# A change to a kernel

A Trainium2 kernel in raw Bass. Each change is traced through the code before it is run; then its result is given, and at the end why.

## The inputs

From the reference program:

~~~python
kernel_name = 'mk_conv_attn_hybrid_d2_conv_nchw96_f8f633'
~~~

The reference program's inputs, by name, type and shape:

~~~text
x: float32 [8, 96, 64, 64]
L0_conv_ln1_g: float32 [96]
L0_conv_ln1_b: float32 [96]
L0_conv_skip_scale: float32 [96]
L0_conv_ln2_g: float32 [96]
L0_conv_ln2_b: float32 [96]
L0_conv_skip_scale2: float32 [96]
L0_conv_in_proj_w: float32 [384, 96]
L0_conv_conv2d_w: float32 [192, 1, 3, 3]
L0_conv_conv2d_b: float32 [192]
L0_conv_x_proj_w: float32 [4, 38, 192]
L0_conv_dt_projs_w: float32 [4, 192, 6]
L0_conv_dt_projs_b: float32 [4, 192]
L0_conv_A_logs: float32 [768, 16]
L0_conv_Ds: float32 [768]
L0_conv_out_norm_g: float32 [192]
L0_conv_out_norm_b: float32 [192]
L0_conv_out_proj_w: float32 [96, 192]
L0_conv_cab_w1: float32 [32, 96, 3, 3]
L0_conv_cab_b1: float32 [32]
L0_conv_cab_w2: float32 [96, 32, 3, 3]
L0_conv_cab_b2: float32 [96]
L0_conv_ca_w1: float32 [3, 96, 1, 1]
L0_conv_ca_b1: float32 [3]
L0_conv_ca_w2: float32 [96, 3, 1, 1]
L0_conv_ca_b2: float32 [96]
L1_attn_Wqkv: float32 [96, 288]
L1_attn_bqkv: float32 [288]
L1_attn_Wff: float32 [96, 96]
L1_attn_bff: float32 [96]
L1_ffn_W1: float32 [384, 96]
L1_ffn_b1: float32 [384]
L1_ffn_W2: float32 [96, 384]
L1_ffn_b2: float32 [96]
~~~

## The kernel

This version passes the check below. Parts that the changes do not touch are left out, as marked.

~~~python
import concourse.bass as bass
# ... lines 2 to 7 stand in the diff
F8 = mybir.dt.float8e5
ALU = mybir.AluOpType
ACT = mybir.ActivationFunctionType
AX_X = mybir.AxisListType.X
NB, C, H, W = 8, 96, 64, 64
L = H * W
DI = 2 * C
DA = 128
DR = DI - DA
NS = 16
RANK = 6
# ... lines 19 to 23 left out
GROUPS = 32
# ... lines 25 to 30 left out
CH = 512
NCH = L // CH
RPC = CH // W
SC = 1024
NSC = L // SC
PAD = W + 2
PE_TAPS = 5
HH = H // 2
POOL_ROWS = HH // 4
OWN_ROWS = HH // 4
SLOTS = 2
# ... lines 42 to 58 stand in the diff
FIRST = 2
STORES = 4
LN_EXP_SET, SOFTPLUS_SET = 6, 24
def column_map():
    at, cols = 0, {}
# ... lines 64 to 75 left out
    at, cols = 0, {}
# ... lines 77 to 80 left out
def setup_columns():
    at, cols = 0, {}
    for name, shape in (("conv_w", (9,)), ("a_log", (6, NS)), ("ds", (2, NDIR)), ("dt_w", (8, 128)), ("sel", (2, NS)), ("w1_t", (HID,)), ("w2_t", (MT, C))):
        cols[name] = (at, shape)
# ... lines 85 to 90 stand in the diff
    x3_col, post_col = pcols["w_x3"][0], pcols["cab1"][0]
    scols, n_scols = setup_columns()
    place = [(nc.sbuf_base + 31) // 32 * 32]
    def put(name, shape, dt):
        size = int(np.prod(shape[1:])) * (4 if dt == F32 else 2 if dt in (BF16, F16) else 1)
        t = nc.alloc_sbuf_tensor_at(name, shape, dt, offset=place[0])
        place[0] += (size + 31) // 32 * 32
        return t
# ... lines 99 to 101 left out
    sel = put("sel", [XR3, NS, 2 * 128], BF16)
# ... lines 103 to 107 left out
    w2_q = put("w2_q", [128, MT, C], F8)
    b1_q8 = put("b1_q8", [128, MT], F8)
    b2_q8 = put("b2_q8", [C, 1], F8)
# ... lines 111 to 118 stand in the diff
    def at(name, shape, dt, offset):
        return nc.alloc_sbuf_tensor_at(name, shape, dt, offset=base + offset)
    KB16 = L * 4
    B0 = 6 * KB16
    PADB = (PAD * PAD * 4 + 31) // 32 * 32
    B1, B2, C0 = B0 + PADB, B0 + 2 * PADB, B0 + 3 * PADB
    def big(name, slot, parts=128):
        return at(name, [parts, L], F32, slot)
    def col(name, p=128, i=None):
        first, shape = cols[name]
        ap = wt[0:p, first:first + int(np.prod(shape))]
        if len(shape) == 2:
            ap = ap.rearrange("p (a b) -> p a b", a=shape[0])
        if len(shape) == 3:
            ap = ap.rearrange("p (a b c) -> p a b c", a=shape[0], b=shape[1])
        return ap if i is None else ap[:, i:i + 1]
    def phase_col(t, name, p=128):
        first, shape = pcols[name]
# ... lines 137 to 143 left out
    def scol(t, name, p=128):
        first, shape = scols[name]
# ... lines 146 to 148 left out
    x_nat = big("x_nat", C0 + 512, C)
# ... lines 150 to 153 left out
    rs1 = big("rs1", 5 * KB16, C)
    pad_a = at("pad_a", [128, PAD, PAD], F32, B0)
    pad_r = at("pad_r", [128, HH + 2, PAD], F32, B1)
# ... lines 157 to 162 stand in the diff
    ur = big("ur", KB16)
    parts = at("parts", [XR3, NDIR, L], BF16, 2 * KB16)
    HALF = KB16 // 2
# ... lines 166 to 171 left out
    hi, mid, low = ([at(f"{n}{i}", [PIECE, L], BF16, o) for i, o in enumerate(where)]
                    for n, where in (("hi", (B1, 4 * KB16)), ("mid", (B1 + HALF, 4 * KB16 + HALF)),
                                     ("low", (C0 + 512 + 4096, 5 * KB16))))
    ya = big("ya", 4 * KB16)
    yr = big("yr", 5 * KB16)
    y5 = big("y5", 0)
    KB4 = SC * 4
    scan_place = iter(range(B0, B0 + 64 * KB4, KB4))
# ... lines 180 to 188 stand in the diff
    rs = big("rs", 3 * KB16)
    gate_a2 = big("gate_a2", B0)
    gate_r2 = big("gate_r2", B1, DR)
# ... lines 192 to 224 left out
    with ExitStack() as ctx:
        ps2 = [ctx.enter_context(nc.psum_tensor(f"ps{i}", [128, SC], F32)) for i in range(4)]
# ... lines 227 to 243 left out
        S = {n: ctx.enter_context(nc.semaphore(n)) for n in names}
# ... lines 245 to 249 left out
        def load_tok(sp, b, tok_in):
            for g in range(GROUPS):
                sp.dma_start(x_tok[:, g, :], xt[b * GROUPS + g]).then_inc(tok_in, 16)
# ... lines 253 to 272 left out
        def group_second(dve):
# ... lines 274 to 277 left out
            dve.scalar_tensor_tensor(gn_work[:, 67:68], gn_work[:, 66:67], gn_work[:, 66:67], gn_work[:, 65:66],
                                     ALU.mult, ALU.add).then_inc(S["gn_dve"], 1)
# ... lines 280 to 296 left out
        with nc.Block() as block:
            @block.sync
            def _(sp):
                sp.dma_start(wt[:, :], weights).then_inc(S["w_loaded"], 16)
                sp.dma_start(setup[:, :], setup_weights).then_inc(S["w_loaded"], 16)
                sp.dma_start(w_x3_sb[:, :], phase_weights[:, x3_col:post_col]).then_inc(S["w_loaded"], 16)
                sp.dma_start(w_x3_up[DR:128, :], phase_weights[0:DR, x3_col:post_col]).then_inc(S["w_loaded"], 16)
# ... lines 304 to 309 stand in the diff
                ln_exp_tables(act)
                group_root(act)
                nc.scalar.activation(a_neg[:, :, :], scol(setup, "a_log"), ACT.Exp).then_inc(S["setup_act"], 1)
            @block.vector
            def _(dve):
                dve.wait_ge(S["w_loaded"], 80 + 16 * GROUPS)
# ... lines 316 to 325 left out
                src = scol(setup, "dt_w", XR3)
                nc.vector.tensor_copy(dt_w[:, 0, :, :], src).then_inc(S["setup_dve"], 1)
                dve.wait_ge(S["setup_dve"], 1)
                nc.vector.tensor_tensor(dt_r[:, :, :], src, dt_w[:, 0, :, :], ALU.subtract).then_inc(S["setup_dve"], 1)
                dve.wait_ge(S["setup_dve"], 2)
                nc.vector.tensor_copy(dt_w[:, 1, :, :], dt_r[:, :, :]).then_inc(S["setup_dve"], 1)
                dve.wait_ge(S["setup_dve"], 3)
                nc.vector.tensor_tensor(dt_w[:, 2, :, :], dt_r[:, :, :], dt_w[:, 1, :, :], ALU.subtract)
                nc.vector.tensor_reduce(d_sum[:, :], scol(setup, "ds"), AX_X, ALU.add).then_inc(S["setup_dve"], 1)
                dve.wait_ge(S["setup_dve"], 4)
                for i in range(2):
                    nc.vector.tensor_scalar(d_diag[:, i, :], col("ident"), d_sum[:, i:i + 1], None, ALU.mult)
                nc.vector.tensor_copy(w1_q[:, :], scol(setup, "w1_t", C), saturate=False)
                nc.vector.tensor_copy(w2_q[:, :, :], scol(setup, "w2_t"), saturate=False)
                nc.vector.tensor_copy(b1_q8[:, :], col("b1"), saturate=False).then_inc(S["setup_dve"], 1)
                nc.vector.tensor_copy(b2_q8[:, :], col("b2", C), saturate=False).then_inc(S["setup_dve"], 1)
                dve.wait_ge(S["setup_dve"], 6)
# ... lines 343 to 345 left out
                nc.vector.tensor_scalar(a_neg[:, :, :], a_neg[:, :, :], -1.0, None, ALU.mult)
                dve.wait_ge(S["setup_pool"], 1)
                w3, w3_up = phase_col(w_x3_sb, "w_x3"), phase_col(w_x3_up, "w_x3")
                for g in range(2):
                    for order in range(2):
                        places = ((w3, order, order, 0, 128), (w3, 2 + order, 2, DR * order, DR * order + DR))
                        for from_, i, src, lo_p, hi_p in places + (((w3_up, 4, 2, DR, 128),) if order == 0 else ()):
# ... lines 353 to 360 stand in the diff
                group_mean(pe)
                group_rows(pe)
            @block.gpsimd
            def _(pool):
                pool.memset(w_xp[:, :, :], 0.0).then_inc(S["setup_pool"], 1)
# ... lines 366 to 386 left out
        def ln_sum(pe, j, src, ready, bank, freed, done):
            pe.wait_ge(ready, j + 1)
            wait_free(pe, freed, j)
            pe.matmul(bank[0:C, :], col("ones_c", C), src[0:C, sl(j)], start=True, stop=True).then_inc(done, 1)
        def ln_center(dve, j, src, bank, mean_mm, cen, centered):
            dve.wait_ge(mean_mm, j + 1)
            dve.tensor_tensor(cen[:, sl(j)], src[0:C, sl(j)], bank[0:C, :], ALU.subtract).then_inc(centered, 1)
# ... lines 394 to 401 left out
        def ln_unit(dve, j, cen, root, rooted, unit, done):
            dve.wait_ge(rooted, j + 1)
            dve.tensor_tensor(unit[0:C, sl(j)], cen[:, sl(j)], root[:, sl(j)], ALU.mult).then_inc(done, 1)
        def prep_a(img):
            bank = dict(zip(("turn0", "turn1", "mean", "za", "var", "halo", "xi", "mix"), sum(ps, [])))
            with nc.Block() as block:
                @block.sync
                def _(sp):
                    for to, from_, count in ((0, 0, 128 + DR), (128 + DR, 384, DR), (128 + 2 * DR, 128, DR),
# ... lines 411 to 416 stand in the diff
                def _(pool):
                    pool.memset(pad_a[:, :, :], 0.0).then_inc(S["pads_zero"], 1)
                    pool.memset(pad_r[:, :, :], 0.0).then_inc(S["pads_zero"], 1)
                    for t in range(PE_TAPS):
                        pool.tensor_tensor(conv_diag[:, t, :], col("ident"), conv_w[:, t:t + 1].broadcast_to([128, 128]),
                                           ALU.mult)
# ... lines 423 to 474 left out
                def _(pe):
                    w_in = w_in_sb[0:C, :]
                    def turn(j):
                        wait_free(pe, S["gn_scaled"], j, 2)
                        for q in range(4):
                            mm = pe.transpose(bank[f"turn{j % 2}"][0:C, q * 128:(q + 1) * 128], x_tok[:, 4 * j + q, :],
                                              col("ident"))
# ... lines 482 to 488 stand in the diff
                        pe.matmul(bank["xi"], w_in[:, 0:128], cen1[:, sl(j)], start=True, stop=True)\
                          .then_inc(S["xi_mm"], 1)
# ... lines 491 to 519 left out
        def prep_b():
# ... lines 521 to 524 left out
            with nc.Block() as block:
                @block.sync
                def _(sp):
# ... lines 528 to 543 left out
                    for g in range(2):
                        for kind in range(2):
                            to_rows(sp, 0, 0, g, kind).then_inc(S["bc_stored"], 16)
# ... lines 547 to 555 left out
                    for g in range(2):
                        for kind in range(2):
                            to_rows(sp, 1, 0, g, kind).then_inc(S["bc_stored"], 16)
# ... lines 559 to 562 left out
                def _(pool):
                    def tap_times(t):
                        tap = pad_r[:, t // 3:t // 3 + POOL_ROWS, t % 3:t % 3 + W]
                        pool.tensor_scalar(rc(conv_tap[:, t % 2, :] if t else conv_acc[:, 0:CH]), tap,
                                           col("conv_wr")[:, t:t + 1], None, ALU.mult).then_inc(S["conv_p"], 1)
# ... lines 568 to 582 left out
                def _(pe):
                    for i in range(NCH // SLOTS):
                        wait_free(pe, S["u_ready"], i, len(conv_ring))
                        for s in range(SLOTS):
                            j = i * SLOTS + s
                            for t in range(PE_TAPS):
                                mm = pe.matmul(conv_bank(i)[:, s * CH:(s + 1) * CH], conv_diag[:, t, :],
                                               pad_a[:, rows(j, t // 3), t % 3:t % 3 + W],
                                               start=(t == 0), stop=(t == PE_TAPS - 1))
                        mm.then_inc(S["conv_mm"], 1)
# ... lines 593 to 624 left out
                def _(act):
# ... lines 626 to 629 left out
                    def gates(j):
# ... lines 631 to 633 left out
                        last.then_inc(S["gates_ready"], 1)
                    def ur_out(src, first, count):
                        bias = col("conv_b", 128, 1)
                        act.activation(ur_rows[:, first * W:(first + count) * W], src, ACT.Silu, bias=bias)
                        turned = ur_cols[:, :, :].rearrange("p w h -> p h w")[:, first:first + count, :]
# ... lines 639 to 674 left out
                def _(dve):
                    def r_tap(t, before=0):
                        if before:
                            acc, first, last = rc(conv_acc[:, CH:SC]), POOL_ROWS, POOL_ROWS + OWN_ROWS
                        else:
                            acc, first, last = rc(ps2[2][:, :]), POOL_ROWS + OWN_ROWS, HH
                        tap = pad_r[:, first + t // 3:last + t // 3, t % 3:t % 3 + W]
                        weight = col("conv_wr")[:, t:t + 1]
                        if t == 0:
                            dve.tensor_scalar(acc, tap, weight, None, ALU.mult).then_inc(S["conv_r"], 1)
                        else:
                            dve.wait_ge(S["conv_r"], before + t)
                            dve.scalar_tensor_tensor(acc, tap, weight, acc, ALU.mult, ALU.add)\
                               .then_inc(S["conv_r"], 1)
                    def a_taps(i):
                        acc = rc(conv_bank(i)[:, :])
                        for k, t in enumerate(range(PE_TAPS, 9)):
                            first = i * SLOTS * RPC + t // 3
# ... lines 693 to 727 left out
        def scan():
            pb, pc, py = ps2[0:2], ps2[2], ps2[3]
            def chunk_at(T, c):
                return c if T < 3 else NSC - 1 - c
# ... lines 732 to 739 left out
            def part_cols(at, k, q, own=slice(0, XR3)):
                return parts[own, k, span(at * SC + q * CH, CH)]
            def each_chunk(body):
                for g in range(6 * NSC):
                    body(g // NSC, g % NSC, ((g - 1) // NSC, (g - 1) % NSC) if g > 0 else None,
# ... lines 745 to 764 stand in the diff
                    def spread_row(T, at, kind, n, dst, landed):
                        if T % 3 < 2:
                            sp.dma_start(dst, bc_dram[2 * (T // 3) + kind, T % 3, n:n + 1, span(at * SC, SC)]
                                         .broadcast_to([128, SC])).then_inc(S[landed], 16)
                        else:
                            for h in range(2):
                                sp.dma_start(dst[DR * h:DR * h + DR, :],
                                             bc_dram[2 * (T // 3) + kind, h, n:n + 1, span(at * SC, SC)]
                                             .broadcast_to([DR, SC])).then_inc(S[landed], 16)
                    def steps(T, c, previous, following):
                        g = c + T * NSC
                        at = chunk_at(T, c)
                        if T == 0 and following[0] == 1:
                            sp.wait_ge(S["bc_stored"], 12 * 16)
                        for n in range(NS):
                            if g * NS + n < LATE // 2:
                                late(2 * n)
# ... lines 782 to 792 stand in the diff
                        else:
# ... lines 794 to 804 stand in the diff
                    pe.sem_inc(S["summed"], CREDIT)
                    def spread(T, at, bank, n):
                        first = (0, 128, 64)[T % 3]
                        own = slice(0, 3 * NS) if T == 0 else slice(0, XR3)
                        for q in range(2):
                            mm = pe.matmul(bank[:, q * CH:(q + 1) * CH], sel[own, n, first:first + 128],
                                           part_cols(at, 2 * (T // 3), q, own), start=True, stop=True)
                        return mm
                    def pre_dt(T, at):
                        ways = [(2 * (T // 3) + T % 3,) * 2] if T % 3 < 2 else \
                            [(2 * (T // 3) + h, 4 + 2 * (T // 3) + h) for h in range(2)]
                        own = slice(6 * NS, XR3) if T == 0 else slice(0, XR3)
                        for q in range(2):
                            for i, (k, w) in enumerate(ways):
                                for p in range(3):
                                    mm = pe.matmul(pc[:, q * CH:(q + 1) * CH], dt_w[own, p, w, :],
                                                   part_cols(at, k, q, own), start=(i == 0 and p == 0),
                                                   stop=(i == len(ways) - 1 and p == 2))
                        mm.then_inc(S["pre_mm"], 1)
                    def turn_b(T, at, g):
                        pe.wait_ge(S["delta_ready"], g + 1)
                        own = slice(0, 3 * NS) if T == 0 else slice(0, XR3)
# ... lines 827 to 835 stand in the diff
                        for j in range(BLOCKS):
                            mm = pe.transpose(pc[:, j * 128:(j + 1) * 128], du[:, g % 2, j * 128:(j + 1) * 128],
# ... lines 838 to 846 stand in the diff
                            pe.wait_ge(S["y_taken"], g + CREDIT)
                        pe.wait_ge(S["weighted"], g * NS + n + 1 + CREDIT)
                        for q in range(2):
                            mm = pe.matmul(py[:, q * CH:(q + 1) * CH], col("ident"),
                                           state[:, slot(g, n), q * CH:(q + 1) * CH],
                                           start=(n == 0), stop=False)
                        mm.then_inc(S["summed"], 1)
                        if n == NS - 1:
                            add_y(g // NSC, chunk_at(g // NSC, g % NSC)).then_inc(S["y_summed"], 1)
                    def add_y(T, at):
                        old = (ua, None, ur, ya, None, yr)[T]
                        for q in range(2):
                            o = py[:, q * CH:(q + 1) * CH]
                            if T % 3 == 1:
                                by_col = ya[:, :].rearrange("p (h w) -> p w h", w=W)[:, rows(2 * at + q), :]
                                mm = pe.matmul(rc(o), col("ident"), by_col, start=False, stop=True)
                            else:
                                mm = pe.matmul(o, d_diag[:, T // 2, :] if T in (0, 2) else col("ident"),
                                               old[:, sl(2 * at + q)], start=False, stop=True)
                        return mm
                    def steps(T, c, previous, following):
# ... lines 868 to 876 stand in the diff
                            for m in SUMS_AT[n]:
                                if n >= OWN_FROM:
                                    add_up(g, m)
                                elif previous:
                                    add_up(g - 1, m)
                            if n == PRE_AT and following:
                                next_at = chunk_at(*following)
# ... lines 884 to 898 left out
                def _(act):
                    for q in ("carried", "y_taken"):
                        act.sem_inc(S[q], CREDIT)
                    def take_y(T, at, g):
# ... lines 903 to 906 left out
                        if T == 5:
                            act.copy(y5[0:DR, span(at * SC, SC)], py[0:DR, :])
                            by_row = y5[DR:128, :].rearrange("p (h w) -> p h w", w=W)
                            last = act.copy(by_row[:, :, span(at * (SC // H), SC // H)],
                                            py[DR:128, :].rearrange("p (w h) -> p h w", h=H))
                        else:
                            last = act.copy(chunk(yr if T == 2 else ya, T, at), like(py[:, :], T))
                        last.then_inc(S["y_taken"], 1)
                    def carry_on(T, g, n):
                        last = SC - 1 if T < 3 else 0
                        act.wait_ge(S["scanned"], g * NS + n + 1 + CREDIT)
                        act.copy(carry[:, n:n + 1], state[:, slot(g, n), last:last + 1]).then_inc(S["carried"], 1)
                    def softplus(T, g):
                        tables(act, SOFTPLUS_SET)
                        act.wait_ge(S["pre_mm"], g + 1)
                        act.activation(pc[:, :], pc[:, :], ACT.Softplus, bias=col("dt_b", 128, T))\
                           .then_inc(S["delta_made"], 1)
                        ln_exp_tables(act)
                    def delta_out(g):
                        act.wait_ge(S["du_ready"], g + 1)
# ... lines 927 to 965 stand in the diff
                            if following:
                                if n == SOFTPLUS_AT:
                                    softplus(following[0], g + 1)
                                if n == DELTA_AT:
                                    delta_out(g + 1)
                                if n == BT_OUT_AT:
# ... lines 972 to 984 stand in the diff
                                carry_on(previous[0], g - 1, NS - 1)
                    softplus(0, 0)
# ... lines 987 to 990 left out
                    carry_on(5, 6 * NSC - 1, NS - 1)
                    take_y(5, 0, 6 * NSC - 1)
                @block.vector
                def _(dve):
                    dve.sem_inc(S["scanned"], CREDIT)
                    def u_of(T, at):
# ... lines 997 to 1003 stand in the diff
                           .then_inc(S["du_ready"], 1)
                    def steps(T, c, previous, following):
                        g = c + T * NSC
                        after = (following[0], chunk_at(*following)) if following else None
# ... lines 1008 to 1026 stand in the diff
                            dve.wait_ge(S["decayed"], g * NS + n + 1)
                            if g * NS + n >= RING:
                                dve.wait_ge(S["summed"], g * NS + n - RING + 1 + CREDIT)
                            if not fresh:
                                dve.wait_ge(S["carried"], (g - 1) * NS + n + 1 + CREDIT)
                            dve.tensor_tensor_scan(state[:, slot(g, n), way], rate, what,
                                                   0.0 if fresh else carry[:, n:n + 1], ALU.mult, ALU.add)\
                               .then_inc(S["scanned"], 1)
                    dve.wait_ge(S["delta_made"], 1)
                    dve.tensor_tensor(du[:, 0, :], pc[:, :], u_of(0, 0), ALU.mult).then_inc(S["du_ready"], 1)
                    each_chunk(steps)
                @block.gpsimd
# ... lines 1039 to 1057 stand in the diff
                                               ALU.mult).then_inc(S["weighted"], 1)
                    each_chunk(steps)
        def post(img, b):
            bank = dict(zip(("yr0", "on_mean0", "on_var", "out", "ln2_mean", "ln2_var", "yr1", "on_mean1"),
                            sum(ps, [])))
            bank.update(cab1_0=ps[3][0], cab1_1=ps[3][1])
            bank.update(zip(("sum0", "sum1", "cab2_0", "cab2_1", "ca1", "ca2"), sum(ps, [])))
            bank.update(zip(("t1_mean", "t1_var", "kv0", "kv1", "kvt", "m", "f"), sum(ps, [])))
            bank.update(zip(("attn", "t2_mean", "t2_var", "y", "h0", "h1", "h2"), sum(ps, [])))
            with nc.Block() as block:
                @block.sync
                def _(sp):
                    for part, here in ((slice(0, FIRST * CH), "back_first"), (slice(FIRST * CH, L), "back_in")):
                        sp.dma_start(gate_a2[:, part], gate_dram[0:DA, part]).then_inc(S[here], 16)
                        sp.dma_start(gate_r2[:, part], gate_dram[DA:DI, part]).then_inc(S[here], 16)
                        sp.dma_start(gn_2[:, part], gn_dram[:, part]).then_inc(S[here], 16)
# ... lines 1074 to 1077 left out
                    following = (b + 1) % NB
# ... lines 1079 to 1082 left out
                    for i in range(STORES):
                        sp.wait_ge(S["y_ready"], NCH // STORES * (i + 1))
                        part = slice(i * L // STORES, (i + 1) * L // STORES)
# ... lines 1086 to 1088 left out
                    sp.wait_ge(S["x_tok_in"], 16 * GROUPS)
                @block.tensor
                def _(pe):
# ... lines 1092 to 1112 left out
                    def cab1(j):
# ... lines 1114 to 1119 left out
                        for t in range(3):
                            mm = pe.matmul(bank[f"cab1_{j % 2}"][0:C, :], phase_col(post_w, "cab1", C)[:, t, :],
                                           cpad[:, rows(j, t), :], start=(t == 0), stop=(t == 2))
                        mm.then_inc(S["cab1_mm"], 1)
# ... lines 1124 to 1130 left out
                    def cab2(j):
# ... lines 1132 to 1136 left out
                        for t in range(3):
                            mm = pe.matmul(bank[f"cab2_{j % 2}"][0:C, :], phase_col(post_w, "cab2", C)[:, t, :],
                                           hs[:, rows(j, t), :], start=(t == 0), stop=(t == 2))
                        mm.then_inc(S["cab2_mm"], 1)
# ... lines 1141 to 1148 left out
                    def pooled_mean():
                        pe.wait_ge(S["pooled"], NCH + 5)
                        pe.wait_ge(S["ln2_log"], NCH)
                        for t, sums in enumerate((17, 16, 18)):
                            mm = pe.matmul(bank["ca1"][0:C, 0:1], phase_col(post_w, "cab2", C)[:, t, :],
                                           small[0:C, sums:sums + 1], start=(t == 0), stop=(t == 2))
                        mm.then_inc(S["pool_mm"], 1)
                    def kv_proj(j):
# ... lines 1157 to 1160 left out
                        for i in (2 * j, 2 * j + 1):
# ... lines 1162 to 1167 left out
                            mm.then_inc(S["kv_mm"], 1)
                    def kv_sum(j):
# ... lines 1170 to 1173 left out
                        if j == NCH - 1:
                            mm.then_inc(S["kvt_mm"], 1)
# ... lines 1176 to 1458 left out
    def put(name, value, p0=0):
        t, (first, shape) = (wt, cols[name]) if name in cols else (wp, pcols[name]) if name in pcols else \
            (ws, scols[name])
        value = _np.asarray(value)
        t[p0:p0 + value.shape[0], first:first + int(_np.prod(shape))] = value.reshape(value.shape[0], -1)
# ... lines 1464 to 1481 left out
        half = slice(DR * (k % 2), DR * (k % 2) + DR)
        T, TR = 3 * (k // 2) + k % 2, 3 * (k // 2) + 2
# ... lines 1484 to 1536 left out
    part = _np.where(row < 6 * NS, row // NS % 3, (row - 6 * NS) // RANK)
# ... lines 1538 to 1561 left out
~~~

## The check

Each version is built for the chip and then run in the instruction-level simulator with its race detector on. The run must end, and the outputs must be finite and agree with the reference within bounds. A version can fail by a data race, a semaphore race, a deadlock, NaN or inf, wrong values, a read of memory that it has not written, or a refusal by the build. The simulator fills memory that was never written with NaN and refuses most reads of bytes that still belong to an earlier tile.

## Change 1, to the kernel above

~~~diff
--- before.py
+++ after.py
@@ -2,6 +2,7 @@
 import numpy as np
 from concourse import mybir
 from contextlib import ExitStack
+from itertools import accumulate
 F32 = mybir.dt.float32
 BF16 = mybir.dt.bfloat16
 F16 = mybir.dt.float16
@@ -42,17 +43,18 @@
 CREDIT = 4
 RING = 7
 CRING = 4
-BRING = 1
 SUMS_AT = ((11,), (12,), (13,), (14,), (15,), (), (0,), (1,), (2,), (3,), (4,), (5,), (6, 7), (8,), (9,), (10,))
 OWN_FROM = 6
-B_AHEAD = 4
-POOLED = (3, 7, 11, 15)
-TURNED = slice(1, 16, 4)
-TURNS = tuple(range(1, 16, 4))
-NP = len(POOLED)
+B_AHEAD = 3
+BY_DVE, BY_POOL, TURNED = "dbt"
+MADE = ("dtdtbtdtdtbtdtdb", "dtdtbtdtdtbtdtdb", "dtbdtdbtddtbdtbd")
+TURNS = (slice(1, 15, 2), slice(1, 15, 2), slice(1, 15, 3))
+TURN_AT = ({1: (12, 13), 3: (14, 15), 5: (1, 3), 7: (4, 5), 9: (5, 6), 11: (7, 8), 13: (9, 10)},) * 2 + \
+    ({1: (12, 13), 4: (14, 15), 7: (1, 3), 10: (4, 5), 13: (8, 9)},)
 BLOCKS = 8
-PRE_AT, SOFTPLUS_AT, DU_AT, DELTA_AT = 1, 2, 5, 7
-BT_AT, BT_OUT_AT, DUT_AT, DUT_OUT_AT = 8, 10, 11, 13
+TRING = 2
+PRE_AT, SOFTPLUS_AT, DU_AT, DELTA_AT = 1, 2, 4, 7
+BT_AT, BT_OUT_AT, DUT_AT, DUT_OUT_AT = 8, 9, 10, 11
 Y_AT = 6
 CAB1_AT, SUM_AT, CAB2_AT, CA_AT, X2_AT = 8, 12, 18, 22, 25
 GN_AT = 17
@@ -85,6 +87,7 @@
         at += int(np.prod(shape))
     return cols, at
 def build(nc, x, weights, phase_weights, setup_weights, out, gate_dram, gn_dram):
+    xp_dram = nc.dram_tensor("xp", (128, 5 * 128), F32, kind="Internal").ap()
     bc_dram = nc.dram_tensor("bc", (NDIR, 2, NS, L), F32, kind="Internal").ap()
     cols, n_cols = column_map()
     pcols, n_pcols = phase_columns()
@@ -111,8 +114,7 @@
     b1_q = put("b1_q", [128, MT], F32)
     b2_q = put("b2_q", [C, 1], F32)
     carry = put("carry", [128, NS], F32)
-    w_xp = put("w_xp", [128, 5, 128], F32)
-    b_t = put("b_t", [128, 2, BLOCKS, 2 * len(TURNS)], F32)
+    b_t = put("b_t", [128, 2, BLOCKS, 10], F32)
     gn_scale = put("gn_scale", [C, GROUPS], F32)
     gn_shift = put("gn_shift", [C, GROUPS], F32)
     base = place[0]
@@ -157,6 +159,7 @@
     gate_a = big("gate_a", B2)
     gate_r = at("gate_r", [128, L // 2], F32, 4 * KB16)
     gn_work = at("gn_work", [C, 352], F32, C0 + 512 + 23552)
+    w_xp = at("w_xp", [128, 5, 128], F32, C0 + 512 + 25088)
     conv_diag = at("conv_diag", [128, PE_TAPS, 128], F32, C0 + 512 + 20480)
     rest = at("rest", [PIECE, SLOTS, CH], F32, C0 + 512)
     ua = big("ua", 0)
@@ -180,9 +183,11 @@
     def scan_buf(name, ring=None):
         first = [next(scan_place) for _ in range(ring or 1)][0]
         return at(name, [128, SC] if ring is None else [128, ring, SC], F32, first)
-    delta, du, decay, state, c_sb, b_sb, dbu = (scan_buf(n, r) for n, r in (
-        ("delta", 2), ("du", 2), ("decay", 2), ("state", RING), ("c_sb", CRING), ("b_sb", BRING), ("dbu", BRING)))
-    du_t, dbu_t = (at(n, [128, BLOCKS, 128], F32, next(scan_place)) for n in ("du_t", "dbu_t"))
+    delta, du, decay, state, c_sb = (scan_buf(n, r) for n, r in (
+        ("delta", 2), ("du", 2), ("decay", 2), ("state", RING), ("c_sb", CRING)))
+    b_sb, dbu = map(scan_buf, ("b_sb", "dbu"))
+    du_t, dbu_t0, dbu_t1 = (at(n, [128, BLOCKS, 128], F32, next(scan_place)) for n in ("du_t", "dbu_t0", "dbu_t1"))
+    dbu_t = (dbu_t0, dbu_t1)
     yrc = big("yrc", 5 * KB16, DR)
     sqa = big("sqa", KB16)
     sqr = big("sqr", 2 * KB16, DR)
@@ -304,6 +309,9 @@
                 load_nat(sp, 0, S["w_loaded"])
                 load_tok(sp, 0, S["w_loaded"])
                 sp.wait_ge(S["w_loaded"], 80 + 16 * GROUPS)
+                sp.wait_ge(S["setup_dve"], 7)
+                sp.dma_start(xp_dram, w_xp[:, :, :].rearrange("p i c -> p (i c)")).then_inc(S["w_loaded"], 16)
+                sp.wait_ge(S["w_loaded"], 96 + 16 * GROUPS)
             @block.scalar
             def _(act):
                 act.wait_ge(S["w_loaded"], 80 + 16 * GROUPS)
@@ -353,8 +361,9 @@
                             for to, st, first, count in ((NS * g, 2 * g, 3 * NS * order, NS),
                                                          (C_ROW + NS * g, 2 * g + 1, 3 * NS * order, NS),
                                                          (DT0 + RANK * g, 2 * g + order, 6 * NS, RANK)):
-                                nc.vector.tensor_copy(w_xp[lo_p:hi_p, i, to:to + count],
-                                                      from_[lo_p:hi_p, st, src, first:first + count])
+                                last = nc.vector.tensor_copy(w_xp[lo_p:hi_p, i, to:to + count],
+                                                             from_[lo_p:hi_p, st, src, first:first + count])
+                last.then_inc(S["setup_dve"], 1)
             @block.tensor
             def _(pe):
                 pe.wait_ge(S["w_loaded"], 80 + 16 * GROUPS)
@@ -411,6 +420,7 @@
                                              (128 + 3 * DR, 256, 128)):
                         sp.dma_start(w_in_sb[:, to:to + count], phase_weights[:, from_:from_ + count])\
                           .then_inc(S["w_in_loaded"], 16)
+                    sp.dma_start(w_xp[:, :, :].rearrange("p i c -> p (i c)"), xp_dram).then_inc(S["w_in_loaded"], 16)
                     sp.wait_ge(S["gn_ready"], NCH)
                     sp.dma_start(gn_dram, gn_t[:, :]).then_inc(S["gn_stored"], 16)
                 @block.gpsimd
@@ -482,7 +492,7 @@
                         mm.then_inc(S["x_turned"], 1)
                     def in_proj(j):
                         if j == 0:
-                            pe.wait_ge(S["w_in_loaded"], 64)
+                            pe.wait_ge(S["w_in_loaded"], 80)
                         pe.wait_ge(S["ln1_ready"], j + 1)
                         low, up = w_in[:, 128:256], w_in[:, 128 + DR:256 + DR]
                         wait_free(pe, S["xi_out"], j)
@@ -745,20 +755,23 @@
                          ((g + 1) // NSC, (g + 1) % NSC) if g + 1 < 6 * NSC else None)
             def slot(g, n):
                 return (g * NS + n) % RING
-            def is_turned(g, n):
-                return n in TURNS and (g, n) != (0, 1)
-            def turns(g, n):
-                return sum(is_turned(h, m) for h in range(g + 1) for m in TURNS if (h, m) <= (g, n))
-            def products(g, n):
-                return g * NS + n + 1 - turns(g, n) - g * NP - sum(m in POOLED for m in range(n + 1))
+            def made(g, n):
+                return BY_DVE if (g, n) == (0, 1) else MADE[g // NSC % 3][n]
+            order_of = [(g, n) for g in range(6 * NSC) for n in range(NS)]
+            counts = {how: list(accumulate((made(g, n) == how for g, n in order_of), initial=0))
+                      for how in (BY_DVE, BY_POOL, TURNED)}
+            def so_far(how, g, n):
+                return counts[how][g * NS + n + 1]
+            def turned_columns(T):
+                return MADE[T % 3].count(TURNED) * len(orders(T))
             def orders(T):
                 return (0,) if T % 3 == 0 else (1,) if T % 3 == 1 else (0, 1)
             def c_landed(T, c, n):
                 before = sum(32 if t % 3 == 2 else 16 for t in range(T)) * (NSC * NS // CRING)
                 return (c * (NS // CRING) + (n // CRING + 1)) * (32 if T % 3 == 2 else 16) + before
-            def b_landed(T, c, i):
-                before = sum(32 if t % 3 == 2 else 16 for t in range(T)) * (NSC * NP // BRING)
-                return (c * (NP // BRING) + (i // BRING + 1)) * (32 if T % 3 == 2 else 16) + before
+            def b_landed(g, n):
+                return sum((32 if h // NSC % 3 == 2 else 16) for h, m in order_of[:g * NS + n + 1]
+                           if made(h, m) == BY_POOL)
             with nc.Block() as block:
                 @block.sync
                 def _(sp):
@@ -782,11 +795,10 @@
                                 late(2 * n + 1)
                             sp.wait_ge(S["weighted"], g * NS + n - CRING + 1 + CREDIT)
                             spread_row(T, at, 1, n, c_sb[:, n % CRING, :], f"c_in_{n % CRING}")
-                            if n + B_AHEAD in POOLED:
-                                spread_b(T, at, g, POOLED.index(n + B_AHEAD))
-                            if n + B_AHEAD - NS in POOLED and following:
-                                spread_b(following[0], chunk_at(*following), g + 1,
-                                         POOLED.index(n + B_AHEAD - NS))
+                            if n + B_AHEAD < NS:
+                                spread_b(T, at, g, n + B_AHEAD)
+                            elif following:
+                                spread_b(following[0], chunk_at(*following), g + 1, n + B_AHEAD - NS)
                     def late(i):
                         if i < 4:
                             to_rows(sp, 1, 1, i // 2, i % 2).then_inc(S["bc_stored"], 16)
@@ -794,11 +806,12 @@
                             p = (i - 4) // 4
                             which = to_parts if i % 2 == 0 else to_parts_dt
                             which(sp, 1, p, i // 2 % 2, (hi, mid, low)[p]).then_inc(S["parts_in"], 16)
-                    def spread_b(T, at, g, i):
-                        sp.wait_ge(S["dbu_pooled"], g * NP + i - BRING + 1 + CREDIT)
-                        spread_row(T, at, 0, POOLED[i], b_sb[:, i % BRING, :], f"b_in_{i % BRING}")
-                    for i in range(sum(m < B_AHEAD for m in POOLED)):
-                        spread_b(0, 0, 0, i)
+                    def spread_b(T, at, g, n):
+                        if made(g, n) == BY_POOL:
+                            sp.wait_ge(S["dbu_pooled"], so_far(BY_POOL, g, n) - 1 + CREDIT)
+                            spread_row(T, at, 0, n, b_sb[:, :], "b_in_0")
+                    for n in range(B_AHEAD):
+                        spread_b(0, 0, 0, n)
                     each_chunk(steps)
                 @block.tensor
                 def _(pe):
@@ -827,9 +840,9 @@
                         first, count = orders(T)[0] * 128, len(orders(T))
                         for j in range(BLOCKS):
                             block_cols = parts[own, 2 * (T // 3), span(at * SC + j * 128, 128)]
-                            out_ = pc[:, 8 * j:8 * j + len(TURNS) * count].rearrange("p (i o) -> p i o", o=count)
-                            mm = pe.matmul(out_, block_cols, sel[own, TURNED, first:first + 128 * count:128],
-                                           start=True, stop=True)
+                            states = sel[own, TURNS[T % 3], first:first + 128 * count:128]
+                            out_ = pc[:, 16 * j:16 * j + turned_columns(T)].rearrange("p (i o) -> p i o", o=count)
+                            mm = pe.matmul(out_, block_cols, states, start=True, stop=True)
                         mm.then_inc(S["bt_mm"], 1)
                     def turn_du(g):
                         pe.wait_ge(S["bt_out"], g + 1)
@@ -838,9 +851,10 @@
                                               col("ident"))
                         mm.then_inc(S["dut_mm"], 1)
                     def turn_back(g, n):
-                        pe.wait_ge(S["dbut_made"], turns(g, n))
+                        pe.wait_ge(S["dbut_made"], so_far(TURNED, g, n))
+                        src = dbu_t[so_far(TURNED, g, n) % TRING]
                         for j in range(BLOCKS):
-                            mm = pe.transpose(pb[n % 2][:, j * 128:(j + 1) * 128], dbu_t[:, j, :], col("ident"))
+                            mm = pe.transpose(pb[n % 2][:, j * 128:(j + 1) * 128], src[:, j, :], col("ident"))
                         mm.then_inc(S["turned"], 1)
                     def add_up(g, n):
                         if n == 0:
@@ -868,9 +882,9 @@
                         g = c + T * NSC
                         at = chunk_at(T, c)
                         for n in range(NS):
-                            if n not in POOLED:
+                            if made(g, n) != BY_POOL:
                                 pe.wait_ge(S["scanned"], g * NS + n - 1 + CREDIT)
-                                if is_turned(g, n):
+                                if made(g, n) == TURNED:
                                     turn_back(g, n)
                                 else:
                                     spread(T, at, pb[n % 2], n).then_inc(S["b_mm"], 1)
@@ -927,39 +941,46 @@
                         act.wait_ge(S["decayed"], max(g - 1, 0) * NS)
                         act.copy(delta[:, g % 2, :], pc[:, :]).then_inc(S["delta_ready"], 1)
                     def b_out(T, g):
-                        count = len(TURNS) * len(orders(T))
+                        count = turned_columns(T)
                         act.wait_ge(S["bt_mm"], g + 1)
                         act.copy(b_t[:, g % 2, :, 0:count],
-                                 pc[:, 0:8 * BLOCKS].rearrange("p (j i) -> p j i", i=8)[:, :, 0:count])\
+                                 pc[:, 0:16 * BLOCKS].rearrange("p (j i) -> p j i", i=16)[:, :, 0:count])\
                            .then_inc(S["bt_out"], 1)
                     def du_out(g):
                         act.wait_ge(S["dut_mm"], g + 1)
                         if g > 0:
-                            act.wait_ge(S["dbut_made"], turns(g - 1, NS - 1))
+                            act.wait_ge(S["dbut_made"], so_far(TURNED, g - 1, NS - 1))
                         act.copy(du_t[:, :, :], pc[:, :].rearrange("p (j d) -> p j d", d=128))\
                            .then_inc(S["dut_out"], 1)
                     def times_b(T, g, n, half):
+                        turn = so_far(TURNED, g, n)
                         if half == 0:
                             act.wait_ge(S["bt_out"], g + 1)
                             act.wait_ge(S["dut_out"], g + 1)
-                            if turns(g, n) > 1:
-                                act.wait_ge(S["turned"], turns(g, n) - 1)
-                        wide = 128 // len(orders(T))
+                            if turn > TRING:
+                                act.wait_ge(S["turned"], turn - TRING)
+                        count = len(orders(T))
+                        wide = 128 // count
                         for j in range(half * BLOCKS // 2, (half + 1) * BLOCKS // 2):
-                            for o in range(len(orders(T))):
-                                i = TURNS.index(n) * len(orders(T)) + o
-                                last = act.activation(dbu_t[:, j, o * wide:(o + 1) * wide],
-                                                      du_t[:, j, o * wide:(o + 1) * wide], ACT.Copy,
+                            for o in range(count):
+                                i = MADE[T % 3][:n].count(TURNED) * count + o
+                                part = slice(o * wide, (o + 1) * wide)
+                                last = act.activation(dbu_t[turn % TRING][:, j, part], du_t[:, j, part], ACT.Copy,
                                                       scale=b_t[:, g % 2, j, i:i + 1])
                         if half == 1:
                             last.then_inc(S["dbut_made"], 1)
+                    def turned_products(T, g, at_step, early):
+                        for n, halves in TURN_AT[T % 3].items():
+                            for half, when in enumerate(halves):
+                                if when == at_step and (n < when) == early and made(g, n) == TURNED:
+                                    times_b(T, g, n, half)
                     def steps(T, c, previous, following):
                         g = c + T * NSC
                         for n in range(NS):
                             if n == 0:
                                 act.wait_ge(S["delta_ready"], g + 1)
                             act.wait_ge(S["scanned"], g * NS + n - 1 + CREDIT)
-                            act.activation(pb[n % 2][:, :] if n in POOLED else decay[:, n % 2, :], delta[:, g % 2, :],
+                            act.activation(pb[n % 2][:, :] if made(g, n) == BY_POOL else decay[:, n % 2, :], delta[:, g % 2, :],
                                            ACT.Exp, scale=a_neg[:, T, n:n + 1]).then_inc(S["decayed"], 1)
                             if n == Y_AT and previous:
                                 take_y(previous[0], chunk_at(*previous), g - 1)
@@ -972,13 +993,8 @@
                                     b_out(following[0], g + 1)
                                 if n == DUT_OUT_AT:
                                     du_out(g + 1)
-                                if n == NS - 1:
-                                    times_b(following[0], g + 1, TURNS[0], 0)
-                            if n == 0 and is_turned(g, TURNS[0]):
-                                times_b(T, g, TURNS[0], 1)
-                            for half in range(2):
-                                if n + 2 - half in TURNS[1:]:
-                                    times_b(T, g, n + 2 - half, half)
+                                turned_products(following[0], g + 1, n, True)
+                            turned_products(T, g, n, False)
                             if n > 0:
                                 carry_on(T, g, n - 1)
                             elif previous:
@@ -997,7 +1013,8 @@
                         return chunk(ur if T % 3 == 2 else ua, T, at)
                     def next_du(T, at, g):
                         dve.wait_ge(S["delta_made"], g + 1)
-                        dve.wait_ge(S["dbu_pooled"], (g - 1) * NP + CREDIT)
+                        if g > 1:
+                            dve.wait_ge(S["dbu_pooled"], so_far(BY_POOL, g - 2, NS - 1) + CREDIT)
                         if g > 1:
                             dve.wait_ge(S["dut_mm"], g - 1)
                         dve.tensor_tensor(like(du[:, g % 2, :], T), like(pc[:, :], T), u_of(T, at), ALU.mult)\
@@ -1008,19 +1025,19 @@
                         way = slice(None, None, 1 if T < 3 else -1)
                         fresh = c == 0
                         for n in range(NS):
-                            if n in POOLED:
-                                dve.wait_ge(S["dbu_pooled"], g * NP + POOLED.index(n) + 1 + CREDIT)
-                                rate, what = pb[n % 2][:, way], dbu[:, POOLED.index(n) % BRING, way]
-                            elif is_turned(g, n):
-                                dve.wait_ge(S["turned"], turns(g, n))
+                            if made(g, n) == BY_POOL:
+                                dve.wait_ge(S["dbu_pooled"], so_far(BY_POOL, g, n) + CREDIT)
+                                rate, what = pb[n % 2][:, way], dbu[:, way]
+                            elif made(g, n) == TURNED:
+                                dve.wait_ge(S["turned"], so_far(TURNED, g, n))
                                 rate, what = decay[:, n % 2, way], pb[n % 2][:, way]
                             else:
-                                dve.wait_ge(S["b_mm"], products(g, n))
+                                dve.wait_ge(S["b_mm"], so_far(BY_DVE, g, n))
                                 if n == 0:
                                     dve.wait_ge(S["du_ready"], g + 1)
                                 dve.tensor_tensor(pb[n % 2][:, :], pb[n % 2][:, :], du[:, g % 2, :], ALU.mult)\
                                    .then_inc(S["dbu_ready"], 1)
-                                dve.wait_ge(S["dbu_ready"], products(g, n))
+                                dve.wait_ge(S["dbu_ready"], so_far(BY_DVE, g, n))
                                 rate, what = decay[:, n % 2, way], pb[n % 2][:, way]
                             if n == DU_AT and after:
                                 next_du(*after, g + 1)
@@ -1039,19 +1056,20 @@
                 def _(pool):
                     pool.sem_inc(S["weighted"], CREDIT)
                     pool.sem_inc(S["dbu_pooled"], CREDIT)
-                    def times_b(T, c, i):
-                        g = c + T * NSC
+                    def times_b(g, n):
+                        before = so_far(BY_POOL, g, n) - 1
                         pool.wait_ge(S["du_ready"], g + 1)
-                        pool.wait_ge(S[f"b_in_{i % BRING}"], b_landed(T, c, i))
-                        last = POOLED[i - BRING] if i >= BRING else POOLED[i - BRING] - NS
-                        pool.wait_ge(S["scanned"], g * NS + last + 1 + CREDIT)
-                        pool.tensor_tensor(dbu[:, i % BRING, :], b_sb[:, i % BRING, :], du[:, g % 2, :], ALU.mult)\
+                        pool.wait_ge(S["b_in_0"], b_landed(g, n))
+                        if before:
+                            h, m = [x for x in order_of if made(*x) == BY_POOL][before - 1]
+                            pool.wait_ge(S["scanned"], h * NS + m + 1 + CREDIT)
+                        pool.tensor_tensor(dbu[:, :], b_sb[:, :], du[:, g % 2, :], ALU.mult)\
                             .then_inc(S["dbu_pooled"], 1)
                     def steps(T, c, previous, following):
                         g = c + T * NSC
                         for n in range(NS):
-                            if n + 2 in POOLED:
-                                times_b(T, c, POOLED.index(n + 2))
+                            if n + 2 < NS and made(g, n + 2) == BY_POOL:
+                                times_b(g, n + 2)
                             pool.wait_ge(S["carried"], g * NS + n + 1 + CREDIT)
                             pool.wait_ge(S[f"c_in_{n % CRING}"], c_landed(T, c, n))
                             pool.tensor_tensor(state[:, slot(g, n), :], state[:, slot(g, n), :], c_sb[:, n % CRING, :],
~~~

### Trace

**Step 1. The hunks, in order.**
- Import of `accumulate`.
- Constants: `BRING` and `POOLED` go. `MADE`, `TURNS` (slices), `TURN_AT` and `TRING = 2` arrive. `B_AHEAD` is 3 and several `*_AT` steps move.
- `xp_dram` is new.
- `w_xp` leaves the persistent area for `C0 + 512 + 25088`, and `b_t` widens to 10.
- Scan buffers: `b_sb` and `dbu` become 2-D, and `dbu_t` becomes two tiles.
- Setup: DVE increments `setup_dve` once more, and sync stores `w_xp` on `w_loaded`.
- `prep_a` reloads `w_xp`, and the `w_in_loaded` wait goes from 64 to 80.
- Scan counters: `made`, `counts`, `so_far`, `turned_columns`, `b_landed`.
- Sync: `spread_b` goes by state number.
- PE: `bt` layout stride 16, `turn_back` takes a ring slot, and the branch uses `made`.
- ACT: `b_out`, `du_out`, `times_b`, and the new `turned_products`.
- DVE: `next_du` waits and the three-way branch.
- Pool: `times_b(g, n)`.

**Step 2. Space and the moved `w_xp`.** PADB is 66·66·4 = 17424, rounded to 17440. B0 = 98304, so C0 = 150624. `gn_work` spans offsets 23552 to 24960 past `C0 + 512`, and `conv_diag` spans 20480 to 23040. `w_xp` spans 25088 to 27648, clear of both. Scan slots go from 21 to 22 and end at 98304 + 22·4096 = 188416. The persistent area shrinks by 2560 and grows by 128. The net rise of the scan top is 1664 bytes; the total cannot be formed. The place of `x_tok` is in left-out lines.

**Step 3. Is `w_xp` stored and reloaded in order?** The visible `setup_dve` increments are 1, 2, 3, 4 (the reduce), then `b1_q8` and `b2_q8` for 6, then `last` for 7. Lines 343 to 345 are left out. Sync waits for 7, stores, and waits for 96 + 512. The earlier loads give 4·16 + 16 + 512 = 592 = 80 + 512, so the store brings 608, which matches. In `prep_a`, four loads plus one give 80, and PE waits for 80 before its first input projection. The store and each reload lie in separate blocks, and setup ends only after the store has landed. No fault shows.

**Step 4. Patterns and columns.** `"dtdtbtdtdtbtdtdb"` has `t` at 1, 3, 5, 7, 9, 11, 13, which is `slice(1, 15, 2)`, seven columns. `"dtbdtdbtddtbdtbd"` has `t` at 1, 4, 7, 10, 13, which is `slice(1, 15, 3)`; two orders make ten columns. Ten fits both `b_t` and the stride of 16. Eight blocks use 128 columns of `pc`, inside its first bank.

**Step 5. The Pool path.** `so_far(BY_POOL, g, n) - 1 + CREDIT` waits for the previous product before the single `b_sb` is refilled. `b_landed` sums 16 or 32 per row. For (0, 4) Pool waits for 16; for (0, 10) it waits for 32 and for scan 4. DVE waits for the product itself before scanning. The credit of 4 is used alike on each side. `next_du(g)` needs slot `g % 2`, last read in chunk g-2, and waits for all Pool products of that chunk. That closes the Pool read of `du`.

**Step 6. Who makes each turned product?** ACT calls `turned_products(following[0], g + 1, n, True)` and `turned_products(T, g, n, False)`. The guard is `when == at_step and (n < when) == early and made(g, n) == TURNED`.
For T type 0, state 1 at (12, 13) and state 3 at (14, 15) are early; states 5, 7, 9, 11, 13 have `when < n` and are made in their own chunk.
A middle trip: during chunk 4, ACT steps 12 to 15 make (5, 1) and (5, 3), then chunk 5 makes 5, 7, 9, 11, 13. The order is by turn number, including step 5, where state 7's half 1 precedes state 9's half 0.

**Step 7. What about the first chunk?** (0, 1) is excepted by `BY_DVE if (g, n) == (0, 1)`. (0, 3) is not: `MADE[0][3]` is `t`. Its early call would have to come from a chunk before chunk 0, since `following` in chunk 0 is chunk 1. The late call tests `(3 < 14) == False`, which is false. The removed code made turned states two steps ahead, so state 5 came from steps 3 and 4 of its own chunk, with no early product for chunk 0 needed beyond the excepted (0, 1). Lines 987 to 990, the prologue after `softplus(0, 0)`, are left out but unchanged, and the old scheme had no turned product to make there. Product (0, 3) has no visible maker.

**Step 8. What does that do to `dbut_made`?** PE at (0, 3) waits for `so_far(TURNED, 0, 3)` = 1.
- ACT steps 1 and 3 make (0, 5), turn 2, into `dbu_t[0]`, and its half 1 raises the count to 1.
- PE's wait passes on that increment and it reads `dbu_t[1 % 2]`, tile `dbu_t1`, which scan has not written. Its bytes are base + 184320 to 188416. Whether an earlier phase left finite values there depends on left-out placements.
- (0, 7) at steps 4 and 5 brings 2, with its ring wait `turned >= 1` met by the bad turn.
- (0, 9) at 5 and 6 brings 3, (0, 11) at 7 and 8 brings 4, and (0, 13) at 9 and 10 brings 5.

**Step 9. Can ACT go on past step 11?** `DUT_OUT_AT` is 11, so it calls `du_out(1)`, which executes `act.wait_ge(S["dbut_made"], so_far(TURNED, 0, 15))`. Chunk 0 has seven `t` less (0, 1), so the value is 6. The count is 5, and only ACT's own `times_b` raises it. Its next increment would be (1, 1) half 1 at step 13, behind this wait on the same queue. ACT waits on itself for ever. PE's (0, 13) also waits for 6, and DVE stalls behind ACT.

**Step 10. Would chunk 1 and later have been sound?** With (0, 3) counted, `du_out(g)` at step 11 would come after state 13's half 1 at step 10 (step 9 for type 2), so only the start is wrong.

**Step 11. Forecast.** Two faults share one cause. The read of `dbu_t1` at (0, 3) comes earlier and may bring NaN, but that depends on unseen placements and on where the simulator checks values. The self-wait of ACT at chunk 0, step 11, is certain on every schedule, since the count stops at 5 against 6. The expected outcome is a hang in the first scan, with NaN reported first as the alternative.

Verdict before the run: it deadlocks (chance of passing: 4 in 100).

### Result

The version produced NaN or inf.

~~~text
NonfiniteError: ps1 has 131072 nan elements, 100%
~~~

## Trying a fix

Steps 7 and 8 found it. ps1 is pb[1], the bank of odd states; its 131072 elements are 128 by 1024, the whole transpose of unwritten dbu_t1 at (0, 3). State (0, 3) needs a maker that exists in chunk 0, as (0, 1) has.

~~~diff
--- before.py
+++ after.py
@@ -757,5 +757,5 @@
                 return (g * NS + n) % RING
             def made(g, n):
-                return BY_DVE if (g, n) == (0, 1) else MADE[g // NSC % 3][n]
+                return BY_DVE if g == 0 and n in (1, 3) else MADE[g // NSC % 3][n]
             order_of = [(g, n) for g in range(6 * NSC) for n in range(NS)]
             counts = {how: list(accumulate((made(g, n) == how for g, n in order_of), initial=0))
~~~

Every engine asks made(), so PE spreads (0, 3), DVE multiplies it, and all counts follow. State (0, 5) becomes turn 1 in dbu_t1; five turned products are made by ACT step 10, so du_out(1) waits for 5 and passes. The b_t column index still counts the raw pattern, matching the PE slice. The remaining risk is a later fault hidden by the early NaN, such as a clash of the moved w_xp with left-out placements. Chance of passing: 88 in 100.

The patched version passed the check.

The run confirms that moving state (0, 3) to DVE removes the NaN and that the counts of all six values of `T` close. It does not test a clash of `w_xp` on its own, and the patched version was not run on a chip. The fault is cured, not masked. The patch gives up one turned product, in chunk 0 alone; its `b_t` column goes unused. Calling ACT's `times_b` before chunk 0 would be the other place to mend. That scan left `dbu_t1` unwritten is printed; that no earlier phase had filled it is likely.

## Why change 1 failed

The rule that decides the case is in the code: a turned product is made only when `(n < when) == early` holds in a call for its own chunk. A state made early therefore needs a preceding chunk. PE's guard is a bare count, which does not say which product raised it, and the check fills unwritten memory with NaN.

Before the change, states 1, 5, 9 and 13 were turned and (0, 1) was excepted. The first turned product, (0, 5), was made in its own chunk. A chip would be harmed too: by the code the product is never computed, and ACT later waits for 6 of 5 (not run).

The trace in hindsight. Steps 7 and 8 found the cause; step 11 ranked it wrongly. It called the read of `dbu_t1` one that "may bring NaN" and put the self-wait of step 9 first as "certain on every schedule". The bad read comes at PE state 3, released by ACT step 3, before `du_out(1)` at ACT step 11, and the hang never had to be reached.

The printed layout favoured NaN. `dbu_t1` is exactly the slot added above the old scan top of 184320. Of the buffers with printed places near there, `x_nat` ends at 167520 and `w_xp` at 178784. Step 8 had the address but compared it with none of these.

Step 9's arithmetic holds, as a second consequence of the same missing product, not run. The patched version does not have it, since its wait is for 5 and state 13 is finished at step 10.

To carry over. When a schedule makes products in the preceding chunk, check each such entry for chunk 0, where no preceding chunk exists. If a bare count guards the ring, follow which product satisfies the wait and which slot is then read. Where nothing has written that slot, rank the read before any later hang.
